# A change to a kernel

A Trainium2 kernel in Tile for eight cores. Each change is traced through the code before it is run; then its result is given, and at the end why.

## The inputs

From the reference program:

~~~python
kernel_name = 'mk_prb_d1_jaxref_r8_732617'
~~~

The reference program's inputs, by name, type and shape, before any split over the cores:

~~~text
L0_attn_x: bfloat16 [4, 1024, 256]
L0_attn_w_qkv: bfloat16 [6144, 256]
L0_attn_w_out: bfloat16 [256, 2048]
L0_ffn_up_kernel: bfloat16 [256, 1024]
L0_ffn_up_bias: bfloat16 [1024]
L0_ffn_down_kernel: bfloat16 [1024, 256]
L0_ffn_down_bias: bfloat16 [256]
~~~

## The kernel

This version passes the check below.

~~~python
import math
import numpy as np
import concourse.bass as bass
import concourse.tile as tile
from concourse import mybir
from concourse.replica_groups import get_cc_xor_peer_info
BF = mybir.dt.bfloat16
F16 = mybir.dt.float16
F32 = mybir.dt.float32
I32 = mybir.dt.int32
U16 = mybir.dt.uint16
ACT = mybir.ActivationFunctionType
ALU = mybir.AluOpType
AX = mybir.AxisListType
S = 1024
D = 256
HD = 128
NH = 8
SCALE = 1.0 / math.sqrt(HD)
SHIFT = 16.0
RCP_MIN, RCP_MAX = 1e-30, 1e18
ORDER = [(h, q) for h in range(5) for q in range(2)] + [(h, q) for q in range(2) for h in range(5, 8)]
def input_shard_spec():
    b = ("core_a", "core_b")
    return {
        "L0_attn_x": (b, None, None),
        "L0_attn_w_out": (None, "hbm"),
        "L0_ffn_up_kernel": (None, "hbm"),
        "L0_ffn_up_bias": ("hbm",),
        "L0_ffn_down_kernel": ("hbm", None),
    }
def _tables():
    inv = 1.0 / 10000.0 ** (np.arange(0, HD, 2, dtype=np.float64) / HD)
    pos = np.arange(S).reshape(128, 8).T.reshape(-1)
    f = np.outer(inv, pos.astype(np.float64))
    cos = np.concatenate([np.cos(f), np.cos(f)], 0)
    sin = np.concatenate([np.sin(f), -np.sin(f)], 0)
    return [a.astype(np.float16) for a in (np.eye(128), cos, sin)]
def kernel(tc, ins, outs):
    nc = tc.nc
    out = outs[0]
    x, wqkv, wout = ins["L0_attn_x"], ins["L0_attn_w_qkv"], ins["L0_attn_w_out"]
    upk, upb = ins["L0_ffn_up_kernel"], ins["L0_ffn_up_bias"]
    dnk, dnb = ins["L0_ffn_down_kernel"], ins["L0_ffn_down_bias"]
    eyeh_d, cos_d, sin_d = [
        nc.inline_tensor(a, name=n) for a, n in zip(_tables(), ("eyeh_c", "cos_c", "sin_c"))
    ]
    from contextlib import ExitStack
    with ExitStack() as st:
        cst = st.enter_context(tc.sbuf_pool(name="cst", bufs=1))
        shr = st.enter_context(tc.sbuf_pool(name="shr", bufs=1))
        work = st.enter_context(tc.sbuf_pool(name="work", bufs=2))
        pps = st.enter_context(tc.sbuf_pool(name="pp", bufs=2))
        ps_s = st.enter_context(tc.psum_pool(name="ps_s", bufs=2))
        ps_o = st.enter_context(tc.psum_pool(name="ps_o", bufs=1))
        ps_m = st.enter_context(tc.psum_pool(name="ps_m", bufs=2))
        V, A, P, G = nc.vector, nc.scalar, nc.tensor, nc.gpsimd
        A.preload_act_table_set("natural_log_exp_and_others")
        x_sb = cst.tile([128, 8, D], BF, name="x_sb")
        xr = x[0].rearrange("(p t) d -> p t d", p=128)
        eyeh = cst.tile([128, 128], F16, name="eyeh")
        cos = cst.tile([128, S], F16, name="cos")
        sin = cst.tile([128, S], F16, name="sin")
        wT = cst.tile([128, 2, 24 * 128], BF, name="wT")
        woT = cst.tile([128, NH, D], BF, name="woT")
        for t in range(0, 8, 2):
            nc.sync.dma_start(out=x_sb[:, t : t + 2], in_=xr[:, t : t + 2])
        nc.scalar.dma_start(out=eyeh[:], in_=eyeh_d[:])
        nc.scalar.dma_start(out=sin[:], in_=sin_d[:])
        nc.scalar.dma_start(out=cos[:], in_=cos_d[:])
        pid = nc.sync.partition_id()
        half = pid % 2
        def load_w(g, a, b):
            nc.sync.dma_start_transpose(
                out=wT[:, :, (g * 8 + a) * 128 : (g * 8 + b) * 128],
                in_=wqkv[bass.ds(half * 1024 + g * 2048 + a * 128, (b - a) * 128), :],
            )
        load_w(1, 0, 1)
        load_w(0, 0, 1)
        load_w(2, 0, 4)
        load_w(1, 1, 4)
        load_w(0, 1, 4)
        load_w(2, 4, 8)
        load_w(1, 4, 8)
        load_w(0, 4, 8)
        nc.sync.dma_start_transpose(out=woT[:], in_=wout[:, :])
        ff = cst.tile([128, 2048], BF, name="ff")
        nc.sync.dma_start(
            out=ff[:, 0:1024].rearrange("p (t n) -> p t n", t=2),
            in_=upk[:, :].rearrange("(t p) n -> p t n", p=128),
        )
        nc.sync.dma_start(
            out=ff[:, 1024:2048].rearrange("p (t n) -> p t n", t=4),
            in_=dnk[:, :].rearrange("(t p) n -> p t n", p=128),
        )
        ub_b = cst.tile([128, 4], BF, name="ub_b")
        with nc.allow_non_contiguous_dma("bias"):
            nc.sync.dma_start(out=ub_b[:], in_=upb[:].rearrange("(t p) -> p t", p=128))
        db_b = cst.tile([128, D], BF, name="db_b")
        nc.sync.dma_start(out=db_b[:], in_=dnb[:].partition_broadcast(128))
        ub = cst.tile([128, 4], F32, name="ub")
        db_h = cst.tile([128, D], F32, name="db_h")
        zero = cst.tile([128, 512], F16, name="zero")
        nc.gpsimd.memset(zero[:], 0.0)
        shift = cst.tile([128, 1], F32, name="shift")
        nc.gpsimd.memset(shift[:], -SHIFT)
        eps = cst.tile([128, 1], F32, name="eps")
        nc.gpsimd.memset(eps[:], 1e-5)
        st.enter_context(
            tc.manual_schedule(
                engines={
                    mybir.EngineType.PE,
                    mybir.EngineType.Activation,
                    mybir.EngineType.DVE,
                    mybir.EngineType.Pool,
                }
            )
        )
        st6 = cst.tile([128, 8, 6], F32, name="st6")
        mv = cst.tile([128, 8, 2], F32, name="mv")
        lnv = cst.tile([128, 8], F32, name="lnv")
        rstd = cst.tile([128, 8], F32, name="rstd")
        nmr = cst.tile([128, 8], F32, name="nmr")
        xn = cst.tile([128, 8, D], F16, name="xn")
        xnT = cst.tile([128, 2, S], F16, name="xnT")
        v_sb = cst.tile([128, 8, NH, 130], F16, name="v_sb")
        G.memset(v_sb[:, :, :, 128:129], 1.0)
        qk = cst.tile([128, 2 * NH, S], F16, name="qk")
        oT = cst.tile([128, NH, S], F16, name="oT")
        rcp = cst.tile([128, NH, 8], F32, name="rcp")
        hT = cst.tile([128, 4, S], BF, name="hT")
        yres = cst.tile([128, 8, D], F32, name="yres")
        ysend = cst.tile([128, 8, D], BF, name="ysend")
        fq = cst.tile([128, 2048], BF, name="fq")
        def ln_stats(t0, n):
            for t in range(t0, t0 + n):
                V.bn_stats(st6[:, t], x_sb[:, t])
        def ln_aggr(t0):
            for t in range(t0, t0 + 4):
                V.bn_aggr(mv[:, t], st6[:, t])
            ln_rstd(t0)
        def ln_rstd(t0):
            sl = slice(t0, t0 + 4)
            A.activation(lnv[:, sl], mv[:, sl, 1], ACT.Ln, bias=eps[:])
            A.activation(rstd[:, sl], lnv[:, sl], ACT.Exp, scale=-0.5)
        def ln_apply(t0):
            sl = slice(t0, t0 + 4)
            V.scalar_tensor_tensor(nmr[:, sl], mv[:, sl, 0], -1.0, rstd[:, sl], ALU.mult, ALU.mult)
            for t in (t0 + 2, t0 + 3):
                A.activation(
                    xn[:, t], x_sb[:, t], ACT.Identity, bias=nmr[:, t : t + 1], scale=rstd[:, t : t + 1]
                )
            for t in (t0, t0 + 1):
                V.tensor_scalar(
                    xn[:, t], x_sb[:, t], mv[:, t, 0:1], rstd[:, t : t + 1], ALU.subtract, ALU.mult
                )
        def warm_up():
            pw = ps_m.tile([128, 512], F32, name="pw", tag="m")
            for _ in range(10):
                P.matmul(pw[:], lhsT=zero[:, 0:128], rhs=zero[:], start=True, stop=True)
        def xn_transpose(t0):
            pt = ps_m.tile([128, 2, 4, 128], F16, name="pt", tag="m")
            for t in range(4):
                for d in range(2):
                    P.transpose(pt[:, d, t], xn[:, t0 + t, d * 128 : (d + 1) * 128], eyeh[:])
            src = pt[:].rearrange("p d t c -> p d (t c)")
            dst = xnT[:, :, t0 * 128 : t0 * 128 + 512]
            A.activation(dst[:, 0], src[:, 0], ACT.Copy)
            V.tensor_copy(dst[:, 1], src[:, 1])
        def residual(t):
            V.scalar_tensor_tensor(yres[:, t], x_sb[:, t], 0.5, db_h[:], ALU.mult, ALU.add)
        def v_proj(g, t):
            pv = ps_m.tile([128, 512], F32, name="pv", tag="m")
            for d in range(2):
                P.matmul(
                    pv[:],
                    lhsT=xnT[:, d, t * 128 : (t + 1) * 128],
                    rhs=wT[:, d, 2048 + g * 512 : 2560 + g * 512],
                    start=d == 0,
                    stop=d == 1,
                )
            dst = v_sb[:, t, g * 4 : g * 4 + 4, 0:128]
            src = pv[:].rearrange("p (h e) -> p h e", h=4)
            if t % 2:
                V.tensor_copy(dst, src)
            else:
                A.activation(dst, src, ACT.Copy)
        raws = {}
        def qk_proj(o, n):
            if o not in raws:
                raws[o] = work.tile([128, S], F16, name="raw", tag="raw")
            pq = ps_m.tile([128, 512], F32, name="pq", tag="m")
            for d in range(2):
                P.matmul(
                    pq[:],
                    lhsT=wT[:, d, o * 128 : (o + 1) * 128],
                    rhs=xnT[:, d, n * 512 : (n + 1) * 512],
                    start=d == 0,
                    stop=d == 1,
                )
            A.activation(raws[o][:, n * 512 : (n + 1) * 512], pq[:], ACT.Copy)
        def rope(o, sl, ce, ae):
            raw = raws[o]
            w = sl.stop - sl.start
            rot = work.tile([128, S], F16, name="rot", tag="rot")
            cs = work.tile([128, S], F16, name="cs", tag="cs")
            V.tensor_tensor(rot[0:64, :w], raw[64:128, sl], sin[64:128, sl], ALU.mult)
            V.tensor_tensor(rot[64:128, :w], raw[0:64, sl], sin[0:64, sl], ALU.mult)
            ce.tensor_tensor(cs[:, :w], raw[:, sl], cos[:, sl], ALU.mult)
            ae.tensor_tensor(qk[:, o, sl], cs[:, :w], rot[:, :w], ALU.add)
        s_of, p_of, o_of = {}, {}, {}
        def unit(i):
            return ORDER[i // 4] + (i % 4,)
        def scores(i):
            scores_mm(i)
            scores_exp(i)
        def scores_mm(i):
            h, qb, p = unit(i)
            if p == 0:
                p_of[h, qb] = pps.tile([128, 8, 512], BF, name="pT", tag="pT")
            s = s_of[i] = ps_s.tile([128, 2, 512], F32, name="s", tag="s")
            for j in range(2):
                kt = 2 * p + j
                P.matmul(
                    s[:, j],
                    lhsT=qk[:, NH + h, kt * 128 : (kt + 1) * 128],
                    rhs=qk[:, h, qb * 512 : (qb + 1) * 512],
                    start=True,
                    stop=True,
                )
        def scores_exp(i):
            h, qb, p = unit(i)
            A.activation(
                p_of[h, qb][:, 2 * p : 2 * p + 2],
                s_of.pop(i)[:],
                ACT.Exp,
                bias=shift[:],
                scale=SCALE,
            )
        def values(i, kts=None):
            h, qb, p = unit(i)
            if p == 0:
                o_of[h, qb] = [
                    ps_o.tile([128, 512], F32, name=f"po{k}", tag=f"po{k}") for k in range(2)
                ]
            for k in range(2):
                values_half(h, qb, k, kts or (2 * p, 2 * p + 1))
                if p == 3:
                    normalize(h, qb, k)
        def values_half(h, qb, k, kts):
            po, pT = o_of[h, qb][k], p_of[h, qb]
            for kt in kts:
                for q in range(2):
                    qt = 2 * k + q
                    P.matmul(
                        po[:, q * 129 : q * 129 + 129],
                        lhsT=pT[:, kt, qt * 128 : (qt + 1) * 128],
                        rhs=v_sb[:, kt, h, 0:129],
                        start=(kt == 0 and q == 0),
                        stop=(kt == 7),
                        skip_group_check=True,
                    )
        on_of = {}
        def normalize(h, qb, k):
            pov = o_of[h, qb][k][:, 0:258].rearrange("p (q e) -> p q e", e=129)
            r = rcp[:, h, qb * 4 + 2 * k : qb * 4 + 2 * k + 2]
            V.reciprocal(r, pov[:, :, 128])
            if k == 0:
                on_of[h, qb] = work.tile([128, 4, 128], F16, name="on", tag="on")
            V.tensor_tensor(
                on_of[h, qb][:, 2 * k : 2 * k + 2],
                pov[:, :, 0:128],
                r.unsqueeze(2).to_broadcast([128, 2, 128]),
                ALU.mult,
            )
        def o_transpose(h, qb, qts=range(4), eng=None):
            if ORDER.index((h, qb)) < 9:
                nc.sync.dma_start_transpose(
                    out=oT[:, h, qb * 512 : (qb + 1) * 512].rearrange("p (a b) -> p a b", a=4),
                    in_=on_of[h, qb][:].rearrange("p a b -> p (a b)"),
                )
                return
            pt = ps_m.tile([128, 4, 128], F16, name="pt", tag="m")
            for qt in qts:
                P.transpose(pt[:, qt], on_of[h, qb][:, qt], eyeh[:])
            a, b = qts[0], qts[-1] + 1
            dst = oT[:, h, qb * 512 + a * 128 : qb * 512 + b * 128]
            src = pt[:, a:b].rearrange("p a b -> p (a b)")
            if eng is A:
                A.activation(dst, src, ACT.Copy)
            else:
                V.tensor_copy(dst, src)
        def quantize_ops():
            T = shr.tile([128, 64, 32], BF, name="qT", offset=0)
            X = shr.tile([128, 64, 32], BF, name="qX", offset=4096)
            B = shr.tile([128, 64, 32], BF, name="qA", offset=8192)
            N = shr.tile([128, 64, 32], BF, name="qN", offset=12288)
            L = shr.tile([128, 64, 32], BF, name="qL", offset=16384)
            am = cst.tile([128, 64], F32, name="am")
            sc = cst.tile([128, 64], F32, name="sc")
            rs = cst.tile([128, 64], F32, name="rs")
            u = lambda ap: ap.bitcast(U16)
            ops = []
            for c in range(4):
                b = slice(16 * c, 16 * c + 16)
                f = slice(512 * c, 512 * c + 512)
                t, x_, a, n, l = T[:, b], X[:, b], B[:, b], N[:, b], L[:, b]
                am_, sc_, rs_ = am[:, b], sc[:, b], rs[:, b]
                bc = lambda ap: ap.unsqueeze(2).to_broadcast([128, 16, 32])
                ops += [
                    lambda t=t, f=f: V.transpose(t.rearrange("p a b -> p (a b)"), ff[:, f]),
                    lambda t=t, am_=am_: V.tensor_reduce(
                        am_, t, AX.X, ALU.max, apply_absolute_value=True
                    ),
                    lambda am_=am_: V.tensor_scalar(am_, am_, 1e-30, None, ALU.max),
                    lambda am_=am_, sc_=sc_: V.tensor_scalar(
                        sc_.bitcast(I32), am_.bitcast(I32), 0x7F800000, None, ALU.bitwise_and
                    ),
                    lambda sc_=sc_: V.tensor_scalar(sc_, sc_, 0.25, None, ALU.mult),
                    lambda sc_=sc_, rs_=rs_: V.reciprocal(rs_, sc_),
                    lambda x_=x_, t=t, rs_=rs_: V.tensor_tensor(x_, t, bc(rs_), ALU.mult),
                    lambda x_=x_, a=a: V.tensor_scalar(u(a), u(x_), 0x7FFF, None, ALU.bitwise_and),
                    lambda n=n, a=a: V.tensor_scalar(u(n), u(a), 32.0, None, ALU.add),
                    lambda n=n: V.tensor_scalar(u(n), u(n), 0x7FC0, None, ALU.bitwise_and),
                    lambda n=n: V.tensor_scalar(n, n, 1.0, 6.0, ALU.max, ALU.min),
                    lambda l=l, a=a: V.tensor_scalar(l, a, 0.25, 0.5, ALU.is_ge, ALU.mult),
                    lambda a=a: V.tensor_scalar(a, a, 0.75, 0.5, ALU.is_ge, ALU.mult),
                    lambda l=l, a=a: V.tensor_tensor(l, l, a, ALU.add),
                    lambda n=n, l=l: V.scalar_tensor_tensor(n, n, -1.0, l, ALU.add, ALU.add),
                    lambda x_=x_: V.tensor_scalar(u(x_), u(x_), 0x8000, None, ALU.bitwise_and),
                    lambda n=n, x_=x_: V.tensor_tensor(u(n), u(n), u(x_), ALU.bitwise_or),
                    lambda t=t, n=n, sc_=sc_: V.tensor_tensor(t, n, bc(sc_), ALU.mult),
                    lambda t=t, f=f: V.transpose(fq[:, f], t.rearrange("p a b -> p (a b)")),
                ]
            return ops
        upq = fq[:, 0:1024].rearrange("p (t n) -> p t n", t=2)
        dnq = fq[:, 1024:2048].rearrange("p (t n) -> p t n", t=4)
        def ffn_up(f, n):
            ph = ps_m.tile([128, 512], F32, name="ph", tag="m")
            for d in range(2):
                P.matmul(
                    ph[:],
                    lhsT=upq[:, d, f * 128 : (f + 1) * 128],
                    rhs=xnT[:, d, n * 512 : (n + 1) * 512],
                    start=d == 0,
                    stop=d == 1,
                )
            A.activation(
                hT[:, f, n * 512 : (n + 1) * 512], ph[:], ACT.Gelu_apprx_tanh, bias=ub[:, f : f + 1]
            )
        def project(t, heads, ffn, dst):
            py = ps_m.tile([128, D], F32, name="py", tag="m")
            ts_ = slice(t * 128, (t + 1) * 128)
            mm = [(hT[:, f, ts_], dnq[:, f]) for f in range(4 if ffn else 0)]
            mm += [(oT[:, h, ts_], woT[:, h]) for h in heads]
            for k, (a, b) in enumerate(mm):
                P.matmul(py[:], lhsT=a, rhs=b, start=k == 0, stop=k == len(mm) - 1)
            V.tensor_tensor(dst[:, t], py[:], yres[:, t], ALU.add)
        def project_last(c):
            ts = (4 + 2 * c, 5 + 2 * c)
            py = ps_s.tile([128, 2, 512], F32, name="s", tag="s")[:, 0]
            for j, t in enumerate(ts):
                P.matmul(
                    py[:, j * D : (j + 1) * D],
                    lhsT=oT[:, 7, t * 128 : (t + 1) * 128],
                    rhs=woT[:, 7],
                    start=True,
                    stop=True,
                )
            sl = slice(ts[0], ts[1] + 1)
            V.tensor_tensor(
                ysend[:, sl], py.rearrange("p (a b) -> p a b", a=2), yres[:, sl], ALU.add
            )
        okf = cst.tile([128, NH, 4], F32, name="okf")
        okb = cst.tile([128, NH, 4], BF, name="okb")
        ones = cst.tile([128, 1], BF, name="ones")
        G.memset(ones[:], 1.0)
        cnt = cst.tile([1, 2], F32, name="cnt")
        cjunk = cst.tile([1, 32], F32, name="cjunk")
        bad = cst.tile([1, 2], I32, name="bad")
        pq_sb = cst.tile([128, S], BF, name="pq_sb")
        pT_sb = cst.tile([128, 8, 128], BF, name="pT_sb")
        eyeb = cst.tile([128, 128], BF, name="eyeb")
        G.tensor_copy(eyeb[:], eyeh[:])
        rmax = cst.tile([128, 1], F32, name="rmax")
        rsum = cst.tile([128, 1], F32, name="rsum")
        on1 = cst.tile([128, 128], F16, name="on1")
        def check_rows(qb):
            r = rcp[:, :, qb * 4 : qb * 4 + 4]
            G.tensor_scalar(okf[:], r, RCP_MIN, None, ALU.is_ge)
            G.tensor_scalar(okb[:], r, RCP_MAX, None, ALU.is_le)
            G.tensor_tensor(okb[:], okb[:], okf[:], ALU.mult)
        def count_rows(qb):
            pm = ps_m.tile([128, 512], F32, name="pm", tag="m")
            P.matmul(
                pm[0:1, 0:32],
                lhsT=ones[:],
                rhs=okb[:].rearrange("p a b -> p (a b)"),
                start=True,
                stop=True,
            )
            A.activation(cjunk[:], pm[0:1, 0:32], ACT.Copy, accum_out=cnt[:, qb : qb + 1])
            G.tensor_scalar(bad[:, qb : qb + 1], cnt[:, qb : qb + 1], 4095.5, None, ALU.is_lt)
        def true_max(qb):
            engines = (
                mybir.EngineType.PE,
                mybir.EngineType.Activation,
                mybir.EngineType.DVE,
            )
            with tc.For_i(0, NH, hint_engines=engines) as h:
                with tc.For_i(0, 4, hint_engines=engines) as qt:
                    true_max_tile(h, qb * 512 + qt * 128)
            if qb == 1:
                for t in range(4, 8):
                    residual(t)
                    project(t, range(NH), True, ysend)
        def true_max_tile(h, q0):
            qf = qk[:].rearrange("p h s -> p (h s)")
            s = ps_s.tile([128, 2, 512], F32, name="s", tag="s")
            for n in range(2):
                P.matmul(
                    s[:, n],
                    lhsT=qf[:, bass.ds(h * S + q0, 128)],
                    rhs=qf[:, bass.ds((h + NH) * S + n * 512, 512)],
                    start=True,
                    stop=True,
                )
            V.tensor_reduce(rmax[:], s[:], AX.XY, ALU.max)
            V.tensor_scalar(rmax[:], rmax[:], -SCALE, None, ALU.mult)
            A.activation(
                pq_sb[:],
                s[:].rearrange("p a b -> p (a b)"),
                ACT.Exp,
                bias=rmax[:],
                scale=SCALE,
                accum_out=rsum[:],
            )
            V.reciprocal(rsum[:], rsum[:])
            pt = ps_m.tile([128, 8, 128], BF, name="ptb", tag="m")
            for kt in range(8):
                P.transpose(pt[:, kt], pq_sb[:, kt * 128 : (kt + 1) * 128], eyeb[:])
            V.tensor_copy(pT_sb[:], pt[:])
            po = ps_m.tile([128, 128], F32, name="pob", tag="m")
            vf = v_sb[:].rearrange("p t h e -> p t (h e)")
            for kt in range(8):
                P.matmul(
                    po[:],
                    lhsT=pT_sb[:, kt],
                    rhs=vf[:, kt, bass.ds(h * 130, 128)],
                    start=kt == 0,
                    stop=kt == 7,
                )
            V.tensor_scalar(on1[:], po[:], rsum[:], None, ALU.mult)
            pt = ps_m.tile([128, 128], F16, name="ptc", tag="m")
            P.transpose(pt[:], on1[:], eyeh[:])
            of = oT[:].rearrange("p h s -> p (h s)")
            V.tensor_copy(of[:, bass.ds(h * S + q0, 128)], pt[:])
        def guard(qb):
            flag = nc.values_load(bad[0:1, qb : qb + 1])
            with tc.If(flag != 0, preferred_fallthrough_block=False):
                true_max(qb)
        spans = [(0, 4), (4, 6), (6, 8)]
        pair, gath = [], []
        for c, (t0, t1) in enumerate(spans):
            n = (t1 - t0) * D
            pair.append(cst.tile([128, n], BF, name=f"pair{c}"))
            gath.append(cst.tile([128, 4, n], BF, name=f"gath{c}"))
        osum = cst.tile([128, 8, D], BF, name="osum")
        outv = out[:].rearrange("b (p t) d -> p b t d", p=128)
        groups = [list(range(8))]
        def route(arm, r, to):
            me = arm.logical - arm.logical % 8 + r
            return get_cc_xor_peer_info(me, r ^ to, node_id_4=arm.node_id_4)
        def arrivals(arm, senders, to):
            return sum(bin(route(arm, k, to).peer_dma_mask).count("1") for k in senders)
        def send(cc, arm, c, to, dst, src, sem):
            via = route(arm, arm.logical % 8, to)
            cc.remote_dma(
                dst,
                src,
                remote_sem=sem,
                pid=via.peer_pid,
                routing_id=via.peer_routing_id,
                dma_engine_mask=via.peer_dma_mask,
            )
        def flat(t, c):
            return t[:, spans[c][0] : spans[c][1]].rearrange("p a b -> p (a b)")
        def hop1(cc, chunks):
            for arm in tc.SwitchCoreId([mybir.EngineType.Pool], n=128):
                r = arm.logical % 8
                if r % 2:
                    for c in chunks:
                        send(cc, arm, c, r - 1, pair[c][:], flat(ysend, c), cc.sems[c])
                else:
                    cc.wait_entry_barrier(synchronizes=[])
                    for c in chunks:
                        cc.wait_inc(cc.sems[c], arrivals(arm, [r + 1], r), acquire=[pair[c][:]])
        def add_pair(c):
            V.tensor_tensor(flat(osum, c), flat(ysend, c), pair[c][:], ALU.add)
        def hop2(cc, chunks):
            for arm in tc.SwitchCoreId([mybir.EngineType.Pool], n=128):
                r = arm.logical % 8
                if r == 0:
                    for c in chunks:
                        n = arrivals(arm, (2, 4, 6), 0)
                        cc.wait_inc(cc.sems[3 + c], n, acquire=[gath[c][:]])
                elif r % 2 == 0:
                    for c in chunks:
                        send(cc, arm, c, 0, gath[c][:, r // 2], flat(osum, c), cc.sems[3 + c])
        def store(c):
            t0, t1 = spans[c]
            nc.scalar.dma_start(out=outv[:, 0, t0:t1], in_=osum[:, t0:t1])
            nc.sync.dma_start(
                out=outv[:, 1:4, t0:t1],
                in_=gath[c][:, 1:4].rearrange("p b (t d) -> p b t d", d=D),
            )
        warm_up()
        ln_stats(0, 4)
        ln_aggr(0)
        ln_stats(4, 2)
        ln_apply(0)
        ln_stats(6, 2)
        xn_transpose(0)
        ln_aggr(4)
        qk_proj(NH, 0)
        qk_proj(0, 0)
        ln_apply(4)
        rope(NH, slice(0, 512), V, V)
        xn_transpose(4)
        rope(0, slice(0, 512), G, V)
        qk_proj(NH, 1)
        rope(NH, slice(512, 1024), V, V)
        v_proj(0, 0)
        scores(0)
        v_proj(0, 2)
        scores(1)
        qk_proj(0, 1)
        v_proj(0, 1)
        rope(0, slice(512, 1024), V, V)
        v_proj(0, 3)
        fill = {i: [] for i in range(64)}
        late = {i: [] for i in range(64)}
        fill[1] += [lambda: v_proj(0, 4), lambda: v_proj(0, 5)]
        fill[2] += [lambda: v_proj(0, 6), lambda: v_proj(0, 7)]
        for h, s0 in ((1, 0), (2, 4), (3, 10), (4, 16), (5, 22), (6, 28), (7, 34)):
            for k, o in enumerate((NH + h, h)):
                for n in range(2):
                    fill[s0 + 2 * k + n] += [lambda o=o, n=n: qk_proj(o, n)]
                late[s0 + 2 * k + 1] += [
                    lambda o=o, e=V if h == 1 else G: rope(o, slice(0, S), e, e)
                ]
        for t, i in enumerate((8, 9, 14, 15, 20, 21, 26, 27)):
            fill[i] += [lambda t=t: v_proj(1, t)]
        for u in range(15):
            h, qb = ORDER[u]
            fill[4 * u + 5] += [lambda h=h, qb=qb: o_transpose(h, qb)]
        for t in range(8):
            late[39 + t // 2] += [lambda t=t: residual(t)]
        qops = quantize_ops()
        i = 4
        while qops:
            for _ in range(1 if i % 6 in (1, 5) and i < 38 else 2):
                if qops:
                    late[i] += [qops.pop(0)]
            i += 1
        for t, i in ((4, 56), (5, 57), (6, 59), (7, 60)):
            fill[i] += [lambda t=t: project(t, [], True, yres)]
        for t in range(4):
            fill[(52, 53, 54, 54)[t] + 1] += [lambda t=t: project(t, range(NH), True, ysend)]
        for t, i in ((4, 61), (5, 62), (6, 62), (7, 63)):
            fill[i] += [lambda t=t: project(t, range(4, 7), False, yres)]
        late[2] += [
            lambda: G.tensor_copy(ub[:], ub_b[:]),
            lambda: G.tensor_scalar(db_h[:], db_b[:], 0.5, None, ALU.mult),
        ]
        late[40] += [lambda t=t: G.memset(t[:], 0.0) for t in pair + gath]
        cc = []
        def open_exchange():
            cc.append(
                st.enter_context(
                    tc.collective(
                        replica_groups=groups, shared_outs=[e[:] for e in pair + gath], sems=6
                    )
                )
            )
        late[49] += [open_exchange]
        late[51] += [lambda: check_rows(0)]
        fill[52] += [lambda: count_rows(0)]
        fill[53] = [lambda: o_transpose(7, 0), lambda: guard(0), lambda: project(0, range(NH), True, ysend)]
        late[55] += [lambda: hop1(cc[0], [0])]
        late[58] += [lambda: add_pair(0), lambda: hop2(cc[0], [0])]
        late[61] += [lambda: store(0)]
        W = 44
        for i in range(64):
            if i == W:
                ffn_up(0, 0)
                ffn_up(1, 0)
                values(W)
                values(W + 1)
                scores_mm(W + 2)
                scores_mm(W + 3)
                for k in range(2, 8):
                    ffn_up(k % 4, k // 4)
                for t in range(4, 8):
                    project(t, range(4), False, yres)
                scores_exp(W + 2)
                scores_exp(W + 3)
                for f in fill[W] + fill[W + 1] + late[W] + late[W + 1]:
                    f()
                continue
            if i == W + 1:
                continue
            for f in fill[i]:
                f()
            if i + 2 < 64:
                scores(i + 2)
            if i < 62:
                values(i)
            elif i == 62:
                values_half(7, 1, 0, (4, 5))
            else:
                values_half(7, 1, 0, (6, 7))
                normalize(7, 1, 0)
                values_half(7, 1, 1, range(4, 8))
                normalize(7, 1, 1)
            for f in late[i]:
                f()
        check_rows(1)
        o_transpose(7, 1, range(0, 2), A)
        project_last(0)
        o_transpose(7, 1, range(2, 4), A)
        count_rows(1)
        project_last(1)
        guard(1)
        hop1(cc[0], [1, 2])
        add_pair(1)
        add_pair(2)
        hop2(cc[0], [1, 2])
        store(1)
        store(2)
~~~

## The check

Each version is built for the chip and then run in the instruction-level simulator with its race detector on. The run must end, and the outputs must be finite and agree with the reference within bounds. A version can fail by a data race, a semaphore race, a deadlock, NaN or inf, wrong values, a read of memory that it has not written, or a refusal by the build. The simulator fills memory that was never written with NaN and refuses most reads of bytes that still belong to an earlier tile. Tile gives a tile its slot at its first write; tiles of one tag take their slots in the order in which the code first writes them, while other ready work may be reordered; a deadlock over slots is found when the kernel is built.

## Change 1, to the kernel above

~~~diff
--- before.py
+++ after.py
@@ -19,7 +19,11 @@
 SCALE = 1.0 / math.sqrt(HD)
 SHIFT = 16.0
 RCP_MIN, RCP_MAX = 1e-30, 1e18
-ORDER = [(h, q) for h in range(5) for q in range(2)] + [(h, q) for q in range(2) for h in range(5, 8)]
+SPANS = [(0, 4), (4, 6), (6, 8)]
+UNITS = [(h, t, 4) for h in range(5) for t in (0, 4)] + [
+    (h, a, b - a) for a, b in SPANS for h in range(5, 8)
+]
+SLOTS = [(u, p) for u, (_, _, n) in enumerate(UNITS) for p in range(n)]
 def input_shard_spec():
     b = ("core_a", "core_b")
     return {
@@ -63,8 +67,8 @@
         sin = cst.tile([128, S], F16, name="sin")
         wT = cst.tile([128, 2, 24 * 128], BF, name="wT")
         woT = cst.tile([128, NH, D], BF, name="woT")
-        for t in range(0, 8, 2):
-            nc.sync.dma_start(out=x_sb[:, t : t + 2], in_=xr[:, t : t + 2])
+        for t, q in ((0, nc.sync), (2, nc.scalar), (4, nc.sync), (6, nc.scalar)):
+            q.dma_start(out=x_sb[:, t : t + 2], in_=xr[:, t : t + 2])
         nc.scalar.dma_start(out=eyeh[:], in_=eyeh_d[:])
         nc.scalar.dma_start(out=sin[:], in_=sin_d[:])
         nc.scalar.dma_start(out=cos[:], in_=cos_d[:])
@@ -154,9 +158,9 @@
                 V.tensor_scalar(
                     xn[:, t], x_sb[:, t], mv[:, t, 0:1], rstd[:, t : t + 1], ALU.subtract, ALU.mult
                 )
-        def warm_up():
-            pw = ps_m.tile([128, 512], F32, name="pw", tag="m")
-            for _ in range(10):
+        pw = ps_o.tile([128, 512], F32, name="pw", tag="po1")
+        def keep_warm(n):
+            for _ in range(n):
                 P.matmul(pw[:], lhsT=zero[:, 0:128], rhs=zero[:], start=True, stop=True)
         def xn_transpose(t0):
             pt = ps_m.tile([128, 2, 4, 128], F16, name="pt", tag="m")
@@ -208,94 +212,129 @@
             V.tensor_tensor(rot[64:128, :w], raw[0:64, sl], sin[0:64, sl], ALU.mult)
             ce.tensor_tensor(cs[:, :w], raw[:, sl], cos[:, sl], ALU.mult)
             ae.tensor_tensor(qk[:, o, sl], cs[:, :w], rot[:, :w], ALU.add)
-        s_of, p_of, o_of = {}, {}, {}
+        s_of, p_of, o_of, on_of = {}, {}, {}, {}
+        o7 = cst.tile([128, 4, 128], BF, name="o7")
         def unit(i):
-            return ORDER[i // 4] + (i % 4,)
+            u, p = SLOTS[i]
+            h, t0, n = UNITS[u]
+            return u, h, t0, n, p
+        def direct(u):
+            return UNITS[u][0] == 7 and UNITS[u][1] >= 4
         def scores(i):
             scores_mm(i)
             scores_exp(i)
         def scores_mm(i):
-            h, qb, p = unit(i)
+            u, h, t0, n, p = unit(i)
             if p == 0:
-                p_of[h, qb] = pps.tile([128, 8, 512], BF, name="pT", tag="pT")
-            s = s_of[i] = ps_s.tile([128, 2, 512], F32, name="s", tag="s")
-            for j in range(2):
-                kt = 2 * p + j
-                P.matmul(
-                    s[:, j],
+                p_of[u] = pps.tile([128, 4096], BF, name="pT", tag="pT")
+            s = s_of[i] = ps_s.tile([128, 1024], F32, name="s", tag="s")
+            w = n * 128
+            for j in range(8 // n):
+                kt = 8 // n * p + j
+                P.matmul(
+                    s[:, j * w : (j + 1) * w],
                     lhsT=qk[:, NH + h, kt * 128 : (kt + 1) * 128],
-                    rhs=qk[:, h, qb * 512 : (qb + 1) * 512],
+                    rhs=qk[:, h, t0 * 128 : t0 * 128 + w],
                     start=True,
                     stop=True,
                 )
         def scores_exp(i):
-            h, qb, p = unit(i)
+            u, h, t0, n, p = unit(i)
             A.activation(
-                p_of[h, qb][:, 2 * p : 2 * p + 2],
+                p_of[u][:, p * 1024 : (p + 1) * 1024],
                 s_of.pop(i)[:],
                 ACT.Exp,
                 bias=shift[:],
                 scale=SCALE,
             )
-        def values(i, kts=None):
-            h, qb, p = unit(i)
+        def values(i):
+            u, h, t0, n, p = unit(i)
             if p == 0:
-                o_of[h, qb] = [
-                    ps_o.tile([128, 512], F32, name=f"po{k}", tag=f"po{k}") for k in range(2)
+                o_of[u] = [
+                    ps_o.tile([128, 512], F32, name=f"po{k}", tag=f"po{k}")
+                    for k in ((0, 1) if n == 4 else (u % 2,))
                 ]
-            for k in range(2):
-                values_half(h, qb, k, kts or (2 * p, 2 * p + 1))
-                if p == 3:
-                    normalize(h, qb, k)
-        def values_half(h, qb, k, kts):
-            po, pT = o_of[h, qb][k], p_of[h, qb]
+            kts = range(8 // n * p, 8 // n * (p + 1))
+            if direct(u):
+                values_direct(u, kts)
+                return
+            for k in range(n // 2):
+                values_half(u, k, kts)
+                if p == n - 1:
+                    normalize(u, k)
+        def values_half(u, k, kts):
+            po, pT = o_of[u][k], p_of[u]
+            h, _, n = UNITS[u]
             for kt in kts:
                 for q in range(2):
-                    qt = 2 * k + q
+                    c = (kt * n + 2 * k + q) * 128
                     P.matmul(
                         po[:, q * 129 : q * 129 + 129],
-                        lhsT=pT[:, kt, qt * 128 : (qt + 1) * 128],
+                        lhsT=pT[:, c : c + 128],
                         rhs=v_sb[:, kt, h, 0:129],
                         start=(kt == 0 and q == 0),
                         stop=(kt == 7),
                         skip_group_check=True,
                     )
-        on_of = {}
-        def normalize(h, qb, k):
-            pov = o_of[h, qb][k][:, 0:258].rearrange("p (q e) -> p q e", e=129)
-            r = rcp[:, h, qb * 4 + 2 * k : qb * 4 + 2 * k + 2]
+        def values_direct(u, kts):
+            po, pT = o_of[u][0], p_of[u]
+            h, _, n = UNITS[u]
+            w = n * 128
+            for kt in kts:
+                P.matmul(
+                    po[:, 0:w],
+                    lhsT=v_sb[:, kt, h, 0:128],
+                    rhs=pT[:, kt * w : (kt + 1) * w],
+                    start=kt == 0,
+                    stop=kt == 7,
+                    skip_group_check=True,
+                )
+            for kt in kts:
+                for q in range(n):
+                    P.matmul(
+                        po[:, w + q : w + q + 1],
+                        lhsT=pT[:, kt * w + q * 128 : kt * w + q * 128 + 128],
+                        rhs=v_sb[:, kt, h, 128:129],
+                        start=False,
+                        stop=kt == 7,
+                        skip_group_check=True,
+                    )
+        def evict_direct(u):
+            _, t0, n = UNITS[u]
+            po = o_of[u][0]
+            h = n // 2
+            src = po[:, 0 : n * 128].rearrange("p (a b) -> p a b", b=128)
+            A.activation(o7[:, t0 - 4 : t0 - 4 + h], src[:, 0:h], ACT.Copy)
+            V.tensor_copy(o7[:, t0 - 4 + h : t0 - 4 + n], src[:, h:n])
+            V.reciprocal(rcp[:, 7, t0 : t0 + n], po[:, n * 128 : n * 128 + n])
+        def normalize(u, k):
+            h, t0, _ = UNITS[u]
+            pov = o_of[u][k][:, 0:258].rearrange("p (q e) -> p q e", e=129)
+            r = rcp[:, h, t0 + 2 * k : t0 + 2 * k + 2]
             V.reciprocal(r, pov[:, :, 128])
             if k == 0:
-                on_of[h, qb] = work.tile([128, 4, 128], F16, name="on", tag="on")
+                on_of[u] = work.tile([128, 4, 128], F16, name="on", tag="on")
             V.tensor_tensor(
-                on_of[h, qb][:, 2 * k : 2 * k + 2],
+                on_of[u][:, 2 * k : 2 * k + 2],
                 pov[:, :, 0:128],
                 r.unsqueeze(2).to_broadcast([128, 2, 128]),
                 ALU.mult,
             )
-        def o_transpose(h, qb, qts=range(4), eng=None):
-            if ORDER.index((h, qb)) < 9:
+        def o_transpose(u):
+            h, t0, n = UNITS[u]
+            dst = oT[:, h, t0 * 128 : (t0 + n) * 128]
+            if u < 9:
                 nc.sync.dma_start_transpose(
-                    out=oT[:, h, qb * 512 : (qb + 1) * 512].rearrange("p (a b) -> p a b", a=4),
-                    in_=on_of[h, qb][:].rearrange("p a b -> p (a b)"),
+                    out=dst.rearrange("p (a b) -> p a b", a=4),
+                    in_=on_of[u][:].rearrange("p a b -> p (a b)"),
                 )
                 return
             pt = ps_m.tile([128, 4, 128], F16, name="pt", tag="m")
-            for qt in qts:
-                P.transpose(pt[:, qt], on_of[h, qb][:, qt], eyeh[:])
-            a, b = qts[0], qts[-1] + 1
-            dst = oT[:, h, qb * 512 + a * 128 : qb * 512 + b * 128]
-            src = pt[:, a:b].rearrange("p a b -> p (a b)")
-            if eng is A:
-                A.activation(dst, src, ACT.Copy)
-            else:
-                V.tensor_copy(dst, src)
+            for q in range(n):
+                P.transpose(pt[:, q], on_of[u][:, q], eyeh[:])
+            A.activation(dst, pt[:, 0:n].rearrange("p a b -> p (a b)"), ACT.Copy)
         def quantize_ops():
-            T = shr.tile([128, 64, 32], BF, name="qT", offset=0)
-            X = shr.tile([128, 64, 32], BF, name="qX", offset=4096)
-            B = shr.tile([128, 64, 32], BF, name="qA", offset=8192)
-            N = shr.tile([128, 64, 32], BF, name="qN", offset=12288)
-            L = shr.tile([128, 64, 32], BF, name="qL", offset=16384)
+            T, X, B, N, L = [shr.tile([128, 32, 32], BF, name=f"q{k}") for k in "TXANL"]
             am = cst.tile([128, 64], F32, name="am")
             sc = cst.tile([128, 64], F32, name="sc")
             rs = cst.tile([128, 64], F32, name="rs")
@@ -304,7 +343,8 @@
             for c in range(4):
                 b = slice(16 * c, 16 * c + 16)
                 f = slice(512 * c, 512 * c + 512)
-                t, x_, a, n, l = T[:, b], X[:, b], B[:, b], N[:, b], L[:, b]
+                b2 = slice(16 * (c % 2), 16 * (c % 2) + 16)
+                t, x_, a, n, l = T[:, b2], X[:, b2], B[:, b2], N[:, b2], L[:, b2]
                 am_, sc_, rs_ = am[:, b], sc[:, b], rs[:, b]
                 bc = lambda ap: ap.unsqueeze(2).to_broadcast([128, 16, 32])
                 ops += [
@@ -357,27 +397,35 @@
                 P.matmul(py[:], lhsT=a, rhs=b, start=k == 0, stop=k == len(mm) - 1)
             V.tensor_tensor(dst[:, t], py[:], yres[:, t], ALU.add)
         def project_last(c):
-            ts = (4 + 2 * c, 5 + 2 * c)
-            py = ps_s.tile([128, 2, 512], F32, name="s", tag="s")[:, 0]
-            for j, t in enumerate(ts):
+            t0, t1 = SPANS[c]
+            py = ps_m.tile([128, 512], F32, name="py", tag="m")
+            for t in range(t0, t1):
+                j = t - t0
                 P.matmul(
                     py[:, j * D : (j + 1) * D],
-                    lhsT=oT[:, 7, t * 128 : (t + 1) * 128],
+                    lhsT=o7[:, t - 4],
                     rhs=woT[:, 7],
                     start=True,
                     stop=True,
                 )
-            sl = slice(ts[0], ts[1] + 1)
-            V.tensor_tensor(
-                ysend[:, sl], py.rearrange("p (a b) -> p a b", a=2), yres[:, sl], ALU.add
-            )
+            for t in range(t0, t1):
+                j = t - t0
+                V.scalar_tensor_tensor(
+                    ysend[:, t],
+                    py[:, j * D : (j + 1) * D],
+                    rcp[:, 7, t : t + 1],
+                    yres[:, t],
+                    ALU.mult,
+                    ALU.add,
+                )
         okf = cst.tile([128, NH, 4], F32, name="okf")
         okb = cst.tile([128, NH, 4], BF, name="okb")
         ones = cst.tile([128, 1], BF, name="ones")
         G.memset(ones[:], 1.0)
-        cnt = cst.tile([1, 2], F32, name="cnt")
+        full = cst.tile([1, 1], F32, name="full")
+        G.memset(full[:], -128.0)
+        bad = cst.tile([1, 4], F32, name="bad")
         cjunk = cst.tile([1, 32], F32, name="cjunk")
-        bad = cst.tile([1, 2], I32, name="bad")
         pq_sb = cst.tile([128, S], BF, name="pq_sb")
         pT_sb = cst.tile([128, 8, 128], BF, name="pT_sb")
         eyeb = cst.tile([128, 128], BF, name="eyeb")
@@ -385,38 +433,41 @@
         rmax = cst.tile([128, 1], F32, name="rmax")
         rsum = cst.tile([128, 1], F32, name="rsum")
         on1 = cst.tile([128, 128], F16, name="on1")
-        def check_rows(qb):
-            r = rcp[:, :, qb * 4 : qb * 4 + 4]
-            G.tensor_scalar(okf[:], r, RCP_MIN, None, ALU.is_ge)
-            G.tensor_scalar(okb[:], r, RCP_MAX, None, ALU.is_le)
-            G.tensor_tensor(okb[:], okb[:], okf[:], ALU.mult)
-        def count_rows(qb):
+        def check_rows(c):
+            t0, t1 = SPANS[c]
+            r = rcp[:, :, t0:t1]
+            f, o = okf[:, :, 0 : t1 - t0], okb[:, :, 0 : t1 - t0]
+            V.tensor_scalar(f, r, RCP_MIN, None, ALU.is_ge)
+            V.scalar_tensor_tensor(o, r, RCP_MAX, f, ALU.is_le, ALU.mult)
+        def count_rows(c):
+            t0, t1 = SPANS[c]
+            w = (t1 - t0) * NH
             pm = ps_m.tile([128, 512], F32, name="pm", tag="m")
-            P.matmul(
-                pm[0:1, 0:32],
-                lhsT=ones[:],
-                rhs=okb[:].rearrange("p a b -> p (a b)"),
-                start=True,
-                stop=True,
-            )
-            A.activation(cjunk[:], pm[0:1, 0:32], ACT.Copy, accum_out=cnt[:, qb : qb + 1])
-            G.tensor_scalar(bad[:, qb : qb + 1], cnt[:, qb : qb + 1], 4095.5, None, ALU.is_lt)
-        def true_max(qb):
+            P.matmul(pm[0:1, 0:w], lhsT=ones[:], rhs=okb[:, :, 0 : t1 - t0], start=True, stop=True)
+            A.activation(
+                cjunk[:, 0:w],
+                pm[0:1, 0:w],
+                ACT.Identity,
+                bias=full[:],
+                accum_out=bad[:, c : c + 1],
+            )
+        def true_max(c):
+            t0, t1 = SPANS[c]
             engines = (
                 mybir.EngineType.PE,
                 mybir.EngineType.Activation,
                 mybir.EngineType.DVE,
             )
             with tc.For_i(0, NH, hint_engines=engines) as h:
-                with tc.For_i(0, 4, hint_engines=engines) as qt:
-                    true_max_tile(h, qb * 512 + qt * 128)
-            if qb == 1:
-                for t in range(4, 8):
+                with tc.For_i(0, t1 - t0, hint_engines=engines) as qt:
+                    true_max_tile(h, t0 * 128 + qt * 128)
+            if c:
+                for t in range(t0, t1):
                     residual(t)
                     project(t, range(NH), True, ysend)
         def true_max_tile(h, q0):
             qf = qk[:].rearrange("p h s -> p (h s)")
-            s = ps_s.tile([128, 2, 512], F32, name="s", tag="s")
+            s = ps_s.tile([128, 1024], F32, name="s", tag="s").rearrange("p (a b) -> p a b", a=2)
             for n in range(2):
                 P.matmul(
                     s[:, n],
@@ -455,13 +506,12 @@
             P.transpose(pt[:], on1[:], eyeh[:])
             of = oT[:].rearrange("p h s -> p (h s)")
             V.tensor_copy(of[:, bass.ds(h * S + q0, 128)], pt[:])
-        def guard(qb):
-            flag = nc.values_load(bad[0:1, qb : qb + 1])
+        def guard(c):
+            flag = nc.values_load(bad[0:1, c : c + 1].bitcast(I32))
             with tc.If(flag != 0, preferred_fallthrough_block=False):
-                true_max(qb)
-        spans = [(0, 4), (4, 6), (6, 8)]
+                true_max(c)
         pair, gath = [], []
-        for c, (t0, t1) in enumerate(spans):
+        for c, (t0, t1) in enumerate(SPANS):
             n = (t1 - t0) * D
             pair.append(cst.tile([128, n], BF, name=f"pair{c}"))
             gath.append(cst.tile([128, 4, n], BF, name=f"gath{c}"))
@@ -484,7 +534,7 @@
                 dma_engine_mask=via.peer_dma_mask,
             )
         def flat(t, c):
-            return t[:, spans[c][0] : spans[c][1]].rearrange("p a b -> p (a b)")
+            return t[:, SPANS[c][0] : SPANS[c][1]].rearrange("p a b -> p (a b)")
         def hop1(cc, chunks):
             for arm in tc.SwitchCoreId([mybir.EngineType.Pool], n=128):
                 r = arm.logical % 8
@@ -508,25 +558,28 @@
                     for c in chunks:
                         send(cc, arm, c, 0, gath[c][:, r // 2], flat(osum, c), cc.sems[3 + c])
         def store(c):
-            t0, t1 = spans[c]
+            t0, t1 = SPANS[c]
             nc.scalar.dma_start(out=outv[:, 0, t0:t1], in_=osum[:, t0:t1])
             nc.sync.dma_start(
                 out=outv[:, 1:4, t0:t1],
                 in_=gath[c][:, 1:4].rearrange("p b (t d) -> p b t d", d=D),
             )
-        warm_up()
+        keep_warm(10)
         ln_stats(0, 4)
         ln_aggr(0)
         ln_stats(4, 2)
         ln_apply(0)
         ln_stats(6, 2)
         xn_transpose(0)
+        keep_warm(3)
         ln_aggr(4)
         qk_proj(NH, 0)
         qk_proj(0, 0)
         ln_apply(4)
         rope(NH, slice(0, 512), V, V)
+        keep_warm(3)
         xn_transpose(4)
+        keep_warm(3)
         rope(0, slice(0, 512), G, V)
         qk_proj(NH, 1)
         rope(NH, slice(512, 1024), V, V)
@@ -551,11 +604,12 @@
                 ]
         for t, i in enumerate((8, 9, 14, 15, 20, 21, 26, 27)):
             fill[i] += [lambda t=t: v_proj(1, t)]
-        for u in range(15):
-            h, qb = ORDER[u]
-            fill[4 * u + 5] += [lambda h=h, qb=qb: o_transpose(h, qb)]
-        for t in range(8):
-            late[39 + t // 2] += [lambda t=t: residual(t)]
+        ends = [max(i for i, (v, _) in enumerate(SLOTS) if v == u) for u in range(len(UNITS))]
+        for u in range(len(UNITS)):
+            if not direct(u):
+                fill[ends[u] + 2] += [lambda u=u: o_transpose(u)]
+        for t in range(4):
+            late[47 + t] += [lambda t=t: residual(t)]
         qops = quantize_ops()
         i = 4
         while qops:
@@ -563,12 +617,6 @@
                 if qops:
                     late[i] += [qops.pop(0)]
             i += 1
-        for t, i in ((4, 56), (5, 57), (6, 59), (7, 60)):
-            fill[i] += [lambda t=t: project(t, [], True, yres)]
-        for t in range(4):
-            fill[(52, 53, 54, 54)[t] + 1] += [lambda t=t: project(t, range(NH), True, ysend)]
-        for t, i in ((4, 61), (5, 62), (6, 62), (7, 63)):
-            fill[i] += [lambda t=t: project(t, range(4, 7), False, yres)]
         late[2] += [
             lambda: G.tensor_copy(ub[:], ub_b[:]),
             lambda: G.tensor_scalar(db_h[:], db_b[:], 0.5, None, ALU.mult),
@@ -583,13 +631,29 @@
                     )
                 )
             )
+        def ffn_down(t):
+            project(t, [], True, yres)
+        def heads46(t):
+            project(t, range(4, 7), False, yres)
+        def head_all(t):
+            project(t, range(NH), True, ysend)
         late[49] += [open_exchange]
         late[51] += [lambda: check_rows(0)]
-        fill[52] += [lambda: count_rows(0)]
-        fill[53] = [lambda: o_transpose(7, 0), lambda: guard(0), lambda: project(0, range(NH), True, ysend)]
-        late[55] += [lambda: hop1(cc[0], [0])]
-        late[58] += [lambda: add_pair(0), lambda: hop2(cc[0], [0])]
-        late[61] += [lambda: store(0)]
+        fill[52] += [lambda: ffn_down(4)]
+        fill[53] += [lambda: count_rows(0), lambda: ffn_down(5)]
+        fill[54] += [lambda: ffn_down(6)]
+        fill[55] += [lambda: guard(0), lambda: head_all(0)]
+        fill[56] += [lambda: head_all(1)]
+        fill[57] += [lambda: head_all(2)]
+        fill[58] += [lambda: head_all(3)]
+        late[57] += [lambda: evict_direct(15), lambda: check_rows(1)]
+        late[58] += [lambda: hop1(cc[0], [0])]
+        fill[59] += [lambda: heads46(4), lambda: heads46(5), lambda: count_rows(1)]
+        fill[60] += [lambda: project_last(1), lambda: ffn_down(7)]
+        late[60] += [lambda: add_pair(0), lambda: hop2(cc[0], [0])]
+        fill[61] += [lambda: guard(1)]
+        late[61] += [lambda: hop1(cc[0], [1])]
+        late[62] += [lambda: heads46(6)]
         W = 44
         for i in range(64):
             if i == W:
@@ -599,6 +663,8 @@
                 values(W + 1)
                 scores_mm(W + 2)
                 scores_mm(W + 3)
+                for t in range(4, 8):
+                    residual(t)
                 for k in range(2, 8):
                     ffn_up(k % 4, k // 4)
                 for t in range(4, 8):
@@ -614,27 +680,20 @@
                 f()
             if i + 2 < 64:
                 scores(i + 2)
-            if i < 62:
-                values(i)
-            elif i == 62:
-                values_half(7, 1, 0, (4, 5))
-            else:
-                values_half(7, 1, 0, (6, 7))
-                normalize(7, 1, 0)
-                values_half(7, 1, 1, range(4, 8))
-                normalize(7, 1, 1)
+            values(i)
             for f in late[i]:
                 f()
-        check_rows(1)
-        o_transpose(7, 1, range(0, 2), A)
-        project_last(0)
-        o_transpose(7, 1, range(2, 4), A)
-        count_rows(1)
-        project_last(1)
-        guard(1)
-        hop1(cc[0], [1, 2])
+        evict_direct(18)
+        check_rows(2)
+        heads46(7)
+        project_last(2)
+        count_rows(2)
         add_pair(1)
+        hop2(cc[0], [1])
+        guard(2)
+        hop1(cc[0], [2])
+        store(0)
+        store(1)
         add_pair(2)
-        hop2(cc[0], [1, 2])
-        store(1)
+        hop2(cc[0], [2])
         store(2)
~~~

### Trace

1. The diff in order.
- Constants: `ORDER` becomes `SPANS`, `UNITS` and `SLOTS`.
- Loads: two of the four `x_sb` loads move to the scalar queue.
- Warm-up: `warm_up` on tag `m` becomes `pw` on tag `po1`, with `keep_warm(n)`.
- Attention: `scores`, `values`, `normalize` and `o_transpose` are keyed by unit `u`. `values_direct`, `evict_direct` and `o7` are new.
- Quantizer: `shr` tiles halve to 32 blocks, indexed by `c % 2`.
- `project_last` uses `o7`, `rcp` and tag `m`.
- `check_rows`, `count_rows`, `true_max` and `guard` work per span. `bad` becomes F32, with a `full` bias.
- Schedule: `fill` and `late` lists and the tail are rewritten; three hop1/hop2 pairs replace two.

2. Unit table. Heads 0 to 4 give u=0..9, n=4, slots 0..39. Span (0,4) gives u=10,11,12 for heads 5,6,7, slots 40..51. Span (4,6) gives u=13,14,15, n=2, slots 52..57. Span (6,8) gives u=16 (slots 58,59), u=17 (60,61) and u=18 (62,63). The total is 64, which agrees with `range(64)`. `direct(u)` holds for u=15 and u=18.

3. Scores. For n=4, w=512 and two matmuls fill columns 0..511 and 512..1023, one bank each. For n=2, w=256 and four matmuls write 256 columns each, none crossing a bank. `start=True` on the second matmul of a bank clears only bits, and each output is a single matmul, so the first keeps its data. The pT offset p*1024 equals kt*w for kt=8//n*p. In `values_half`, `c = (kt * n + 2 * k + q) * 128`; kt=7, n=2, q=1 gives 1920..2047, inside the 2048 columns written. The indexing agrees.

4. PSUM tags. `ps_s` takes 2×2 banks, `ps_o` two, `ps_m` two: eight. `pw` takes `po1`; its last write is `keep_warm(3)` before any `values`, so unit 0's `po1` follows it. Short units use `u % 2`: u=13 po1, 14 po0, 15 po1, 16 po0, 17 po1, 18 po0. The next po1 after u=15 is first written in values(60), and `late[57] += [lambda: evict_direct(15), ...]` reads the old one earlier. No slot cycle appears.

5. Does `values_direct` break accumulation by sharing one bank between numerator (columns 0..255) and denominators (256, 257)? At kt=0 the numerator's start clears the whole bank's bits, as the Trainium skill's PSUM page states. The denominators with `start=False` then overwrite at kt=0 and add afterwards. The only start in the group is the first matmul issued there, and the columns are disjoint. The result po[e, q] is the transposed unnormalised output, which `lhsT=o7[:, t - 4]` needs; `rcp[:, 7, t : t + 1]` then scales each output row.

6. Row check. `okb` is written by check_rows(0) at late[51], read by count_rows(0) at fill[53], and rewritten at late[57]. Each column sum is 128, so Identity with bias -128 accumulates 0.0, whose bits are integer zero. `full` is written by `G.memset(full[:], -128.0)`. For span 1, rcp of heads 5, 6 and 7 is written at slots 53, 55 and late[57], ahead of `check_rows(1)` in the same list. The flag is sound.

7. Quantizer tiles. Chunks 0 and 2 share a half, but the ops are emitted one chunk after another, and chunk 0's final transpose into `fq` precedes chunk 2's first write. `residual(4..7)` now runs in the W block ahead of `project(t, range(4), False, yres)`, and `residual(0..3)` at late[47..50] precedes head_all at fill[55..58]. Each `yres` has a writer first.

8. Who writes `oT` before each projection? The writer is `fill[ends[u] + 2] += [lambda u=u: o_transpose(u)]`. The list:
- u=10: end 43, fill[45]; u=11: 47, fill[49]; u=12: 51, fill[53]. head_all(0) is at fill[55], later.
- u=13: 53, fill[55]; u=14: 55, fill[57]. heads46(4) and heads46(5) are at fill[59], later.
- u=16: 59, fill[61]; u=17: 61, fill[63].

9. Against the last pair: `late[62] += [lambda: heads46(6)]`. heads46(6) is `project(6, range(4, 7), False, yres)`, so its matmuls take `oT[:, h, 768:896]` for h=4, 5, 6. h=4 comes from u=9 and h=5 from u=16 at fill[61]. h=6 comes from u=17, whose o_transpose sits in fill[63].

10. Does fill[63] somehow run ahead of late[62]? The loop does `for f in fill[i]`, then `scores(i + 2)`, `values(i)`, `for f in late[i]`. At i=62 late[62] runs; fill[63] starts only at i=63. So the read of `oT[:, 6, 768:896]` is traced, and issued on PE, before its write. A dependency tracker orders a later write after an earlier read; it does not move the write forward. PE is also in the `manual_schedule` set.

11. Could another line have written those bytes? o_transpose(14) writes head 6 columns 512..767 only, and o_transpose(11) columns 0..511. The true_max paths at guard(0) and guard(1) cover columns 0..767 and run only when the flag is nonzero. guard(2) comes after the loop. No memset of `oT` exists. Hence columns 768..895 of head 6 are unwritten when the third matmul of heads46(6) loads them as lhsT. heads46(7) after the loop is in order.

12. Remaining places. project_last(1) at fill[60] follows heads46(4), heads46(5) and evict_direct(15). hop1 for chunk 1 at late[61] follows guard(1) at fill[61]. hop2 per chunk waits on its own `cc.sems[3 + c]`. `wait_entry_barrier` is now called once more per receiving core; its body is not printed. The 3-D `okb[:, :, 0 : t1 - t0]` rhs has 32 or 16 elements, matching w.

13. Forecast. The fault of steps 9 to 11 holds on every schedule: a PE read of never-written `oT` bytes. The read itself is met first; NaN in `yres` tile 6 and then in the output would be its consequence. No earlier certain fault was found, so a failure as a read of unwritten memory is expected.

Verdict before the run: it reads memory that it has not written, or goes out of bounds (chance of passing: 4 in 100).

### Result

The version read memory that it had not written, or went out of bounds.

~~~text
concourse.bass_interp.WorkerFailure: Worker process crashed during simulation: 8 (exit code 1)
Worker 8 raised RuntimeError: Attempt to read data for sbuf tensor oT_167 (id: 29) accessed memory that's uninitialized
~~~

## Trying a fix

Steps 9 to 11 found it: the never-written `oT_167` bytes are `oT[:, 6, 768:896]`, read by `heads46(6)` in `late[62]`, while unit 17 is transposed in `fill[63]`. Worker 8 names the reader. The read has to follow that transpose; no other projection has the slip.

~~~diff
--- before.py
+++ after.py
@@ -654,5 +654,5 @@
         fill[61] += [lambda: guard(1)]
         late[61] += [lambda: hop1(cc[0], [1])]
-        late[62] += [lambda: heads46(6)]
+        fill[63] += [lambda: heads46(6)]
         W = 44
         for i in range(64):
~~~

The loop that appends `o_transpose(17)` to `fill[63]` runs earlier, so `heads46(6)` now stands behind it in that list and reads written columns. It still precedes `project_last(2)` and `guard(2)`. The two `m` tiles are taken and read in turn, so no slot cycle appears. What remains is a fault in the exchange or row check that the first stop hid; their recount shows none. Chance of passing: 85 in 100.

The patched version passed the check.

The run confirms that reading after the transpose ends the failure. It was not run on a chip. The patch cures the fault and keeps the change whole. The matmuls of `heads46(6)` now stand ahead of `values(63)` and wait there for the copy into `oT`; the tail beside `heads46(7)` would do too. "Worker 8 names the reader" is false: it names a simulation process, not an instruction.

## Why change 1 failed

Tracked dependencies keep the order in which the code writes a read and a later write; they do not bring the write forward. That order comes from the code, and the refusal of unwritten bytes from the stated check.

In the earlier kernel the heads-4-to-6 projection of tile 6 stood in fill[62], and the head-6 transpose covering it in fill[61], since 4·14+5 = 61.

A chip would be harmed too, by the code: leftover SBUF bytes would enter `yres` tile 6, and on the normal path nothing projects head 6 of that tile again (not run on a chip).

The trace in hindsight. The forecast was right. Steps 8 to 10 decided it, by setting the slot of unit 17's transpose against that of its reader; step 11 excluded another writer, and these four hold. Recounted: the slots of units 10 to 18, the eight PSUM banks, the `po0`/`po1` alternation and the 32 or 16 `okb` elements all agree with the code. Step 12 left the body of `wait_entry_barrier` open. The first result settles the `oT` read and that no earlier fault stopped the run. The patched version, which keeps the three exchanges, passed the same check. It moves no other reader of `oT`, which singles out `heads46(6)`.

To carry over. When a schedule is rewritten as per-slot lists, compute for each projection the slot of the transpose that writes every head and tile it reads, and check that the writer runs first, in an earlier list or earlier in the same list, especially for the last units.
